# A change to a kernel

A Trainium2 kernel in Tile for eight cores. Each change is traced through the code before it is run; then its result is given, and at the end why.

## The inputs

From the reference program:

~~~python
kernel_name = 'mk_sandwich_d1_jaxref_r4_da796e'
~~~

The reference program's inputs, by name, type and shape, before any split over the cores:

~~~text
L0_attn_x: bfloat16 [8, 512, 512]
L0_attn_w_attn: bfloat16 [512, 1536]
L0_attn_b_attn: bfloat16 [1536]
L0_attn_w_proj: bfloat16 [512, 512]
L0_attn_b_proj: bfloat16 [512]
L0_ffn_w_fc: bfloat16 [2048, 512]
L0_ffn_w_proj: bfloat16 [512, 2048]
~~~

## The kernel

This version passes the check below.

~~~python
from contextlib import ExitStack
from concourse import mybir, bass
from concourse.libnrt import PhysicalAddress, get_dma_mask_from_physical, logical_to_physical_core_id
BF = mybir.dt.bfloat16
F32 = mybir.dt.float32
I32 = mybir.dt.int32
ACT = mybir.ActivationFunctionType
ALU = mybir.AluOpType
AX = mybir.AxisListType
ET = mybir.EngineType
T, E, H, HD, F = 512, 512, 16, 32, 2048
NT = T // 128
NE = E // 128
BUSY = (ET.PE, ET.Activation, ET.DVE, ET.Pool)
GROUPS = [list(range(8))]
ROOT_E = 22.625
V_SCALE = ROOT_E / E ** 0.5
def input_shard_spec():
    a = ("core_a", "core_b", "hbm")
    return {
        "L0_attn_x": (a, None, None),
        "L0_ffn_w_fc": (a, None),
        "L0_ffn_w_proj": (None, a),
    }
def kernel(tc, ins, outs):
    nc = tc.nc
    out = outs[0]
    V, S, G, PE = nc.vector, nc.scalar, nc.gpsimd, nc.tensor
    with ExitStack() as es:
        sb = es.enter_context(tc.sbuf_pool(name="sb", bufs=1))
        wk = es.enter_context(tc.sbuf_pool(name="wk", bufs=3))
        ps = es.enter_context(tc.psum_pool(name="ps", bufs=1))
        xin = ins["L0_attn_x"][0].rearrange("(i p) e -> p i e", p=128)
        wa = ins["L0_attn_w_attn"].rearrange("(c p) (w e) -> p c w e", p=128, w=3)
        x = [sb.tile([128, E], BF, name=f"x{i}") for i in range(NT)]
        wqk = [sb.tile([128, NE, 2, 256], BF, name=f"wqk{k}") for k in range(2)]
        wfc = sb.tile([128, 2, E], BF, name="wfc")
        wpj = sb.tile([128, NE, 256], BF, name="wpj")
        wv = sb.tile([128, NE, E], BF, name="wv")
        wo = sb.tile([128, NE, E], BF, name="wo")
        nc.sync.dma_start(out=x[0][:], in_=xin[:, 0, :])
        nc.sync.dma_start(out=x[1][:], in_=xin[:, 1, :])
        nc.sync.dma_start(out=wqk[0][:, :, 0, :], in_=wa[:, :, 0, 0:256])
        nc.sync.dma_start(out=wqk[0][:, :, 1, :], in_=wa[:, :, 1, 0:256])
        nc.sync.dma_start(out=wfc[:], in_=ins["L0_ffn_w_fc"].rearrange("(q p) d -> p q d", p=128))
        nc.sync.dma_start(out=wpj[:], in_=ins["L0_ffn_w_proj"].rearrange("(c p) h -> p c h", p=128))
        nc.sync.dma_start(out=wv[:], in_=wa[:, :, 2, :])
        nc.sync.dma_start(out=x[2][:], in_=xin[:, 2, :])
        nc.sync.dma_start(out=x[3][:], in_=xin[:, 3, :])
        nc.sync.dma_start(out=wqk[1][:, :, 0, :], in_=wa[:, :, 0, 256:512])
        nc.sync.dma_start(out=wqk[1][:, :, 1, :], in_=wa[:, :, 1, 256:512])
        nc.sync.dma_start(out=wo[:], in_=ins["L0_attn_w_proj"].rearrange("(c p) e -> p c e", p=128))
        ba = ins["L0_attn_b_attn"]
        bv = sb.tile([128, E], BF, name="bv")
        bqk_r = sb.tile([8, 128], BF, name="bqk_r")
        bo = sb.tile([128, E], BF, name="bo")
        es.enter_context(tc.manual_schedule(engines={ET.PE, ET.Activation, ET.DVE, ET.Pool}))
        wsrc = sb.tile([128, 512], BF, name="wsrc")
        V.memset(wsrc[:], 0.0)
        V.memset(bo[:], 0.0)
        ident = sb.tile([128, 128], BF, name="ident")
        G.memset(ident[:], 0.0)
        G.affine_select(ident[:], ident[:], [[-1, 128]], ALU.not_equal, 1.0, base=0, channel_multiplier=1)
        nhalf = sb.tile([128, 8], F32, name="nhalf")
        G.memset(nhalf[:], -0.5)
        G.dma_start(out=bv[:], in_=ba[1024:1536].partition_broadcast(128))
        G.dma_start(out=bqk_r[:], in_=ba[0:1024].rearrange("(g p) -> g p", p=128))
        ones_f = sb.tile([128, 128], F32, name="ones_f")
        ones_b = sb.tile([128, 128], BF, name="ones_b")
        vaug = sb.tile([128, NT, H, HD + 1], BF, name="vaug")
        hT = [sb.tile([128, 16, 128], BF, name=f"hT{j}") for j in range(NT)]
        S.activation(nhalf[:, 4:8], nhalf[:, 0:4], ACT.Exp)
        warm = ps.tile([128, 512], F32, name="warm", tag="mm", bufs=2)
        for _ in range(10):
            PE.matmul(warm[:], lhsT=wsrc[:, 0:128], rhs=wsrc[:], start=True, stop=True)
        def rsqrt(dst, src):
            G.tensor_tensor(dst, src, nhalf[:, 0:src.shape[-1]], ALU.pow)
        def rsqrt_plus(dst, src, eps):
            v = wk.tile([128, 1], F32, name="v")
            V.tensor_scalar(v[:], src, eps, None, ALU.add)
            rsqrt(dst, v[:])
        def transpose4(src4, tag="av"):
            t = ps.tile([128, 4, 128], BF, name="tp", tag=tag, bufs=2)
            for c in range(4):
                PE.transpose(t[:, c, :], src4(c), ident[:])
            return t
        xnT = sb.tile([128, NE, T], BF, name="xnT")
        mv = sb.tile([128, NT, 2], F32, name="mv1")
        ve = sb.tile([128, NT], F32, name="ve1")
        r1 = [sb.tile([128, 1], F32, name=f"r1_{k}") for k in range(NT)]
        xsum = sb.tile([128, 2], F32, name="xsum")
        junk = sb.tile([128, 1024], BF, name="junk")
        xn = {}
        def ln_stats(i):
            st = wk.tile([128, 6], F32, name="st")
            V.bn_stats(st[:], x[i][:])
            V.bn_aggr(mv[:, i, :], st[:])
            rsqrt_plus(r1[i][:], mv[:, i, 1:2], 1e-5)
        def ln_stats_act(i):
            S.activation(junk[:, 0:E], x[i][:], ACT.Copy, accum_out=xsum[:, 0:1])
            S.activation(junk[:, 0:E], x[i][:], ACT.Square, accum_out=xsum[:, 1:2])
        def ln_stats_act2(i):
            V.tensor_scalar(mv[:, i, 0:1], xsum[:, 0:1], 1.0 / E, None, ALU.mult)
            m2 = wk.tile([128, 1], F32, name="m2")
            V.scalar_tensor_tensor(m2[:], mv[:, i, 0:1], 1.0, mv[:, i, 0:1], ALU.mult, ALU.mult)
            V.tensor_scalar(mv[:, i, 1:2], xsum[:, 1:2], 1.0 / E, 1e-5, ALU.mult, ALU.add)
            V.tensor_tensor(ve[:, i:i + 1], mv[:, i, 1:2], m2[:], ALU.subtract)
            rsqrt(r1[i][:], ve[:, i:i + 1])
        def ln_apply(i):
            xn[i] = wk.tile([128, E], BF, name="xn", bufs=4)
            V.tensor_scalar(xn[i][:], x[i][:], mv[:, i, 0:1], r1[i][:], ALU.subtract, ALU.mult)
        mean23 = sb.tile([128, 2], F32, name="mean23")
        r23 = sb.tile([128, 2], F32, name="r23")
        v23 = sb.tile([128, 2], F32, name="v23")
        sq3 = sb.tile([128, 2], F32, name="sq3")
        def ln_sums3():
            S.activation(junk[:, 0:E], x[3][:], ACT.Copy, accum_out=sq3[:, 0:1])
            S.activation(junk[:, 0:E], x[3][:], ACT.Square, accum_out=sq3[:, 1:2])
        def ln_stats2():
            st = wk.tile([128, 6], F32, name="st")
            V.bn_stats(st[:], x[2][:])
            m = wk.tile([128, 2], F32, name="m")
            V.bn_aggr(m[:], st[:])
            V.tensor_scalar(v23[:, 0:1], m[:, 1:2], 1e-5, None, ALU.add)
            V.tensor_copy(mean23[:, 0:1], m[:, 0:1])
        def ln_stats3():
            V.tensor_scalar(mean23[:, 1:2], sq3[:, 0:1], 1.0 / E, None, ALU.mult)
            m2 = wk.tile([128, 1], F32, name="m2")
            V.tensor_tensor(m2[:], mean23[:, 1:2], mean23[:, 1:2], ALU.mult)
            V.tensor_scalar(v23[:, 1:2], sq3[:, 1:2], 1.0 / E, 1e-5, ALU.mult, ALU.add)
            V.tensor_tensor(v23[:, 1:2], v23[:, 1:2], m2[:], ALU.subtract)
            rsqrt(r23[:], v23[:])
        def ln_apply23(i):
            xn[i] = wk.tile([128, E], BF, name="xn", bufs=4)
            V.tensor_scalar(xn[i][:], x[i][:], mean23[:, i - 2:i - 1], r23[:, i - 2:i - 1], ALU.subtract, ALU.mult)
        def x_T(i, copy, tag="av"):
            t = transpose4(lambda c: xn[i][:, c * 128:(c + 1) * 128], tag)
            copy(xnT[:, :, i * 128:(i + 1) * 128], t[:])
        def v_proj(i):
            p = ps.tile([128, E], F32, name="mm", tag="mm", bufs=2)
            for c in range(NE):
                PE.matmul(p[:], lhsT=xnT[:, c, i * 128:(i + 1) * 128], rhs=wv[:, c, :], start=c == 0, stop=c == NE - 1)
            V.scalar_tensor_tensor(vaug[:, i, :, 0:HD], p[:].rearrange("p (h d) -> p h d", d=HD), V_SCALE,
                                   bv[:].rearrange("p (h d) -> p h d", d=HD), ALU.mult, ALU.add)
        asum = sb.tile([128, 2], F32, name="asum")
        every_s = sb.tile([128, 8, 2], F32, name="every_s")
        bqk = sb.tile([128, 4, 2], F32, name="bqk")
        w1r = sb.tile([128, NE, 256], BF, name="w1r")
        w2r = sb.tile([128, 2, E], BF, name="w2r")
        with tc.collective(replica_groups=GROUPS, shared_outs=[every_s[:]], sems=1) as cc:
            ln_stats_act(1)
            ln_stats(0)
            ln_stats_act2(1)
            ln_apply(0)
            ln_apply(1)
            G.dma_start(out=bo[0:1, :], in_=ins["L0_attn_b_proj"][:].rearrange("(o e) -> o e", o=1))
            G.memset(vaug[:, :, :, HD:HD + 1], ROOT_E)
            G.memset(ones_f[:], 1.0)
            G.memset(ones_b[:], 1.0)
            x_T(0, S.copy)
            x_T(1, V.tensor_copy)
            tb = ps.tile([128, 8], BF, name="tb", tag="av", bufs=2)
            PE.transpose(tb[:], bqk_r[:], ident[0:8, 0:8])
            V.tensor_copy(bqk[:], tb[:].rearrange("p (w g) -> p g w", w=2))
            V.tensor_scalar(bv[:], bv[:], V_SCALE, None, ALU.mult)
            S.activation(junk[:], wfc[:].rearrange("p c o -> p (c o)"), ACT.Abs, accum_out=asum[:, 0:1])
            S.activation(junk[:], wpj[:].rearrange("p c o -> p (c o)"), ACT.Abs, accum_out=asum[:, 1:2])
            cc.remote_dma_broadcast_einops(every_s[:], asum[:], remote_sem=cc.sems[0], repeat="R p f -> S p R f")
            cc.wait_inc(cc.sems[0], 16, acquire=[every_s[:]])
        qk = [sb.tile([128, 4, 2, 256], BF, name=f"qk{k}") for k in range(2)]
        O = [sb.tile([128, 2, E], BF, name=f"O{j}") for j in range(2)]
        ri_all = sb.tile([128, 8, 2, 4], F32, name="ri_all")
        def qk_proj(half, g):
            p = ps.tile([128, 2, 256], F32, name="mm", tag="mm", bufs=2)
            for which in range(2):
                w = wqk[g // 2][:, :, which, (g % 2) * 128:(g % 2 + 1) * 128]
                for c in range(NE):
                    PE.matmul(p[:, which, :], lhsT=w[:, c, :], rhs=xnT[:, c, half * 256:half * 256 + 256], start=c == 0, stop=c == NE - 1)
            V.tensor_tensor(qk[half][:, g], p[:], bqk[:, g, :].unsqueeze(2).to_broadcast([128, 2, 256]), ALU.add)
        def qk_first():
            ps_ = [ps.tile([128, 2, 256], F32, name="mm", tag="mm", bufs=2) for _ in range(2)]
            for i in range(2):
                for g in range(2):
                    for which in range(2):
                        for c in range(NE):
                            PE.matmul(ps_[g][:, which, i * 128:i * 128 + 128], lhsT=wqk[0][:, c, which, g * 128:g * 128 + 128],
                                      rhs=xnT[:, c, i * 128:i * 128 + 128], start=c == 0, stop=c == NE - 1)
            for g in range(2):
                V.tensor_tensor(qk[0][:, g], ps_[g][:], bqk[:, g, :].unsqueeze(2).to_broadcast([128, 2, 256]), ALU.add)
        class Quad:
            def __init__(self, g, half):
                self.g, self.half = g, half
                self.q0 = half * 256
                tiles = [(i, max(self.q0, i * 128)) for i in range(2 * half + 2)]
                self.chunks = [tiles] if half == 0 else [tiles[0:2], tiles[2:4]]
                self.pt = {}
            def scores(self, n):
                g, q0 = self.g, self.q0
                sc = [ps.tile([128, 2, 512], F32, name="sc", tag="sc", bufs=2) for _ in range(2)]
                off = 0
                for i, t0 in self.chunks[n]:
                    w = q0 + 256 - t0
                    for h in range(4):
                        a = 32 * h
                        PE.matmul(sc[h // 2][:, h % 2, off:off + w], lhsT=qk[i // 2][a:a + 32, g, 1, (i % 2) * 128:(i % 2 + 1) * 128],
                                  rhs=qk[self.half][a:a + 32, g, 0, t0 - q0:256], start=True, stop=True, tile_position=(a, 0))
                    off += w
                for pr in range(2):
                    p = wk.tile([128, 2, 512], BF, name="pt", bufs=6)
                    S.activation(p[:, :, 0:off], sc[pr][:, :, 0:off], ACT.Exp)
                    o = 0
                    for i, t0 in self.chunks[n]:
                        self.pt[pr, i] = (p, o, t0)
                        o += q0 + 256 - t0
                    if off < 512:
                        m = p[:].rearrange("p h (c b t) -> p h c b t", c=2, b=2)[:, :, :, 0, :]
                        G.affine_select(m, m, [[0, 2], [0, 2], [1, 128]], ALU.is_ge, 0.0, base=0, channel_multiplier=-1)
            def values(self, out=True):
                g, half = self.g, self.half
                bank = ps.tile([128, 512], F32, name="av", tag="av", bufs=2)
                av = bank[:, 0:8 * HD + 8].rearrange("p (j h d) -> p j h d", j=2, h=4)
                for h in range(4):
                    for jj in range(2):
                        j = 2 * half + jj
                        for i in range(j + 1):
                            p, o, t0 = self.pt[h // 2, i]
                            o += j * 128 - t0
                            PE.matmul(av[:, jj, h, :], lhsT=p[:, h % 2, o:o + 128], rhs=vaug[:, i, 4 * g + h, :], start=i == 0, stop=i == j)
                self.av = av
                if out:
                    self.out()
            def out(self):
                g, half, av = self.g, self.half, self.av
                ri = ri_all[:, half * 4 + g]
                V.reciprocal(ri, av[:, :, :, HD])
                V.tensor_tensor(O[half][:, :, 128 * g:128 * g + 128].rearrange("p j (h d) -> p j h d", d=HD), av[:, :, :, 0:HD],
                                ri.unsqueeze(3).to_broadcast([128, 2, 4, HD]), ALU.mult)
        cnt = sb.tile([128, 1], F32, name="cnt")
        flag = sb.tile([1, 1], I32, name="flag")
        def count_safe():
            lo = wk.tile([128, 64], F32, name="lo", bufs=1)
            f = ri_all[:].rearrange("p u j h -> p (u j h)")
            V.tensor_scalar(lo[:], f, 2.0 ** -60, None, ALU.is_gt)
            V.scalar_tensor_tensor(lo[:], f, 2.0 ** 60, lo[:], ALU.is_lt, ALU.mult, accum_out=cnt[:])
        def set_flag():
            n = ps.tile([1, 1], F32, name="n", tag="av", bufs=2)
            PE.matmul(n[:], lhsT=cnt[:], rhs=ones_f[:, 0:1], start=True, stop=True)
            V.tensor_scalar(flag[:], n[:], 64.0 * 128 - 0.5, None, ALU.is_lt)
        def attention_true_max():
            for h in range(H):
                g, a = h // 4, 32 * (h % 4)
                for j in range(NT):
                    w = (j + 1) * 128
                    sc = ps.tile([128, 512], F32, name="sc1", tag="av", bufs=2)
                    for i in range(j + 1):
                        PE.matmul(sc[:, i * 128:(i + 1) * 128], lhsT=qk[j // 2][a:a + 32, g, 0, (j % 2) * 128:(j % 2 + 1) * 128],
                                  rhs=qk[i // 2][a:a + 32, g, 1, (i % 2) * 128:(i % 2 + 1) * 128], start=True, stop=True, tile_position=(a, 0))
                    s = wk.tile([128, E], F32, name="zz", bufs=2)
                    V.tensor_copy(s[:, 0:w], sc[:, 0:w])
                    G.affine_select(s[:, w - 128:w], s[:, w - 128:w], [[-1, 128]], ALU.is_ge, -3e38, base=0, channel_multiplier=1)
                    nm = wk.tile([128, 1], F32, name="nmu")
                    V.tensor_reduce(nm[:], s[:, 0:w], axis=AX.X, op=ALU.max)
                    V.tensor_scalar(nm[:], nm[:], -1.0, None, ALU.mult)
                    p = wk.tile([128, 2, 512], BF, name="pt", bufs=6)
                    S.activation(p[:, 0, 0:w], s[:, 0:w], ACT.Exp, bias=nm[:])
                    t = ps.tile([128, 4, 128], BF, name="tp", tag="av", bufs=2)
                    for i in range(j + 1):
                        PE.transpose(t[:, i, :], p[:, 0, i * 128:(i + 1) * 128], ident[:])
                    V.tensor_copy(p[:, 1, 0:w], t[:].rearrange("p i t -> p (i t)")[:, 0:w])
                    av = ps.tile([128, HD + 1], F32, name="av1", tag="av", bufs=2)
                    for i in range(j + 1):
                        PE.matmul(av[:], lhsT=p[:, 1, i * 128:(i + 1) * 128], rhs=vaug[:, i, h, :], start=i == 0, stop=i == j)
                    ri = wk.tile([128, 1], F32, name="mu2")
                    V.reciprocal(ri[:], av[:, HD:HD + 1])
                    V.tensor_scalar(O[j // 2][:, j % 2, h * HD:(h + 1) * HD], av[:, 0:HD], ri[:], None, ALU.mult)
        gam = sb.tile([128, 2], F32, name="gam")
        ig2 = sb.tile([128, 1], F32, name="ig2")
        thr = sb.tile([128, 2], F32, name="thr")
        nthr = sb.tile([128, 2], F32, name="nthr")
        w1m = sb.tile([128, 1024], BF, name="w1m")
        w2m = sb.tile([128, 1024], BF, name="w2m")
        csm = sb.tile([128, 4], F32, name="csm")
        w1T = sb.tile([128, 8, 1024], BF, name="w1T")
        w2T = sb.tile([128, 8, 1024], BF, name="w2T")
        cs8 = sb.tile([128, 8, 4], F32, name="cs8")
        csb = sb.tile([128, E], F32, name="csb")
        def w_transposes(n):
            if n < 2:
                t = transpose4(lambda c: wfc[:, n, c * 128:(c + 1) * 128])
                V.tensor_copy(w1r[:, :, n * 128:(n + 1) * 128], t[:])
            else:
                q = n - 2
                t = transpose4(lambda c: wpj[:, c, q * 128:(q + 1) * 128])
                V.tensor_copy(w2r[:, q, :].rearrange("p (c o) -> p c o", o=128), t[:])
        tot = sb.tile([128, 2], F32, name="tot")
        def totals():
            V.tensor_reduce(tot[:], every_s[:].rearrange("p r f -> p f r"), axis=AX.X, op=ALU.add)
        def gammas():
            pg = ps.tile([128, 2], F32, name="pg", tag="av", bufs=2)
            PE.matmul(pg[:], lhsT=ones_f[:], rhs=tot[:], start=True, stop=True)
            V.tensor_scalar(gam[:], pg[:], 1.0 / (F * E), None, ALU.mult)
            V.tensor_scalar(thr[:], gam[:], 1e-6, 0.5, ALU.add, ALU.mult)
            V.tensor_scalar(nthr[:], thr[:], -1.0, None, ALU.mult)
        def inv_gamma():
            V.tensor_scalar(ig2[:], gam[:, 1:2], gam[:, 1:2], 1e5, ALU.mult, ALU.mult)
            V.reciprocal(ig2[:], ig2[:])
        def ternary(k, src, dst):
            f = src[:].rearrange("p c o -> p (c o)")
            lt = wk.tile([128, 1024], BF, name="lt", bufs=1)
            V.tensor_scalar(lt[:], f, nthr[:, k:k + 1], None, ALU.is_lt)
            V.scalar_tensor_tensor(dst[:], f, thr[:, k:k + 1], lt[:], ALU.is_gt, ALU.subtract)
        def my_colsum():
            pc = ps.tile([128, 4], F32, name="pc", tag="av", bufs=2)
            for c in range(4):
                for q in range(2):
                    PE.matmul(pc[:, c:c + 1], lhsT=w2m[:, q * 512 + c * 128:q * 512 + c * 128 + 128], rhs=ones_b[:, 0:1], start=q == 0, stop=q == 1)
            V.tensor_copy(csm[:], pc[:])
        cs = sb.tile([128, 4], F32, name="cs")
        cs_hi = sb.tile([128, 4], BF, name="cs_hi")
        cs_lo = sb.tile([128, 4], BF, name="cs_lo")
        def colsum_parts():
            V.tensor_reduce(cs[:], cs8[:].rearrange("p r c -> p c r"), axis=AX.X, op=ALU.add)
            V.tensor_copy(cs_hi[:], cs[:])
            V.tensor_tensor(cs_lo[:], cs[:], cs_hi[:], ALU.subtract)
        def colsum():
            pcs = ps.tile([128, 2, E], F32, name="sc", tag="sc", bufs=2)
            for c in range(4):
                for n, part in enumerate((cs_hi, cs_lo)):
                    PE.matmul(pcs[:, 0, c * 128:(c + 1) * 128], lhsT=part[:, c:c + 1].to_broadcast([128, 128]), rhs=ident[:], start=n == 0, stop=n == 1)
            V.tensor_copy(csb[:], pcs[:, 0, :])
        x1 = [sb.tile([128, E], F32, name=f"x1_{j}") for j in range(NT)]
        nmr = [sb.tile([128, 1], F32, name=f"nmr{j}") for j in range(NT)]
        x2 = [sb.tile([128, E], BF, name=f"x2_{j}") for j in range(NT)]
        oT = [sb.tile([128, NE, 128], BF, name=f"oT{j}") for j in range(NT)]
        x2T = [sb.tile([128, NE, 128], BF, name=f"x2T{j}") for j in range(NT)]
        def stats(src):
            st = wk.tile([128, 6], F32, name="st")
            V.bn_stats(st[:], src)
            m = wk.tile([128, 2], F32, name="m")
            V.bn_aggr(m[:], st[:])
            return m
        pj = {}
        def bridge(j, tag="mm"):
            t = transpose4(lambda c: O[j // 2][:, j % 2, c * 128:(c + 1) * 128])
            V.tensor_copy(oT[j][:], t[:])
            yield
            if j not in pj:
                pj[j] = ps.tile([128, E], F32, name="mm", tag=tag, bufs=2)
            p = pj[j]
            for c in range(NE):
                PE.matmul(p[:], lhsT=oT[j][:, c, :], rhs=wo[:, c, :], start=c == 0, stop=False)
            PE.matmul(p[:], lhsT=ones_b[:], rhs=bo[:], start=False, stop=True)
            yield
            m = stats(p[:])
            r = wk.tile([128, 1], F32, name="r")
            rsqrt_plus(r[:], m[:, 1:2], 1e-5)
            yield
            V.scalar_tensor_tensor(x1[j][:], p[:], r[:], x[j][:], ALU.mult, ALU.add)
            V.scalar_tensor_tensor(nmr[j][:], m[:, 0:1], -1.0, r[:], ALU.mult, ALU.mult)
            m = stats(x1[j][:])
            v = wk.tile([128, 1], F32, name="v")
            V.tensor_scalar(v[:], m[:, 1:2], 1.0 + 1e-6, 1e-11, ALU.mult, ALU.add)
            r = wk.tile([128, 1], F32, name="r")
            rsqrt(r[:], v[:])
            yield
            V.tensor_scalar(x2[j][:], x1[j][:], m[:, 0:1], r[:], ALU.subtract, ALU.mult)
            yield
            t = transpose4(lambda c: x2[j][:, c * 128:(c + 1) * 128])
            V.tensor_copy(x2T[j][:], t[:])
            yield
        w1v = w1T[:].rearrange("p r (c q o) -> p r c q o", c=NE, q=2)
        w2v = w2T[:].rearrange("p r (q o) -> p r q o", q=2)
        res = [sb.tile([128, E], BF, name=f"res{j}") for j in range(NT)]
        h2 = {}
        def ffn1_up(j, k0, dst):
            for kk in range(4):
                k = k0 + kk
                for c in range(NE):
                    PE.matmul(dst[:, kk * 128:(kk + 1) * 128], lhsT=w1v[:, k // 2, c, k % 2, :], rhs=x2T[j][:, c, :], start=c == 0, stop=c == NE - 1)
        def gelu(j, k0, n, src):
            S.activation(hT[j][:, k0:k0 + n, :], src, ACT.Gelu, scale=gam[:, 0:1])
        def ffn1(j, half):
            sc = ps.tile([128, 2, 512], F32, name="sc", tag="sc", bufs=2)
            for q in range(2):
                ffn1_up(j, half * 8 + q * 4, sc[:, q, :])
            gelu(j, half * 8, 8, sc[:].rearrange("p b (k t) -> p (b k) t", t=128))
        def squares(j, halves=(0, 1)):
            if j not in h2:
                h2[j] = wk.tile([128, 16, 128], BF, name="h2", bufs=2)
            for half in halves:
                S.activation(h2[j][:, half * 8:half * 8 + 8, :], hT[j][:, half * 8:half * 8 + 8, :], ACT.Square)
        addends = {}
        pairs = [[sb.tile([128, 2, 128], BF, name=f"pair{j}_{w}") for w in range(2)] for j in range(NT)]
        scratch = {V: junk[:].rearrange("p (n t) -> p n t", t=128), G: w1r[:].rearrange("p c (q t) -> p (c q) t", t=128)}
        def fold(j, w, engine, n=16):
            t = src = (hT, h2)[w][j]
            addends[j, w] = [pairs[j][w][:, k, :] for k in range(2)] + [src[:, k, :] for k in range(n, 16)]
            while n > 2:
                n //= 2
                d = scratch[engine] if n > 2 else pairs[j][w]
                engine.tensor_tensor(d[:, 0:n, :], t[:, 0:n, :], t[:, n:2 * n, :], ALU.add)
                t = d
        acc = {}
        pre = {}
        def sums(j):
            steps = sums_steps(j)
            next(steps)
            next(steps)
            return steps
        def sums_steps(j):
            gr = []
            for w in range(2):
                parts = addends[j, w]
                gr.append(ps.tile([128, 1], F32, name="gr", tag="av", bufs=2))
                for n, part in enumerate(parts):
                    PE.matmul(gr[w][:], lhsT=part, rhs=ones_b[:, 0:1], start=n == 0, stop=n == len(parts) - 1)
                if w == 0:
                    yield
            g1, g2 = gr
            nmu = wk.tile([128, 1], F32, name="nmu")
            mu2 = wk.tile([128, 1], F32, name="mu2")
            v = wk.tile([128, 1], F32, name="vh")
            e2 = wk.tile([128, 1], F32, name="e2")
            acc[j, 0] = nmu, e2
            yield
            V.tensor_scalar(nmu[:], g1[:], -1.0 / F, None, ALU.mult)
            yield
            V.tensor_scalar(mu2[:], nmu[:], nmu[:], -1e-6, ALU.mult, ALU.add)
            yield
            V.scalar_tensor_tensor(v[:], g2[:], 1.0 / F, mu2[:], ALU.mult, ALU.subtract)
            yield
            V.tensor_scalar(e2[:], v[:], ig2[:], None, ALU.mult)
            yield
        CUT = {NT - 1: [(0, 384), (384, 512)]}
        def product(j, part=None, ks=range(16)):
            cuts = CUT.get(j, [(0, E)])
            if (j, 1) not in acc:
                acc[j, 1] = [ps.tile([128, E], F32, name="mm", tag="mm", bufs=2) for _ in cuts]
            for i, (a, b) in enumerate(cuts):
                if part in (None, i):
                    for k in ks:
                        PE.matmul(acc[j, 1][i][:, 0:b - a], lhsT=hT[j][:, k, :], rhs=w2v[:, k // 2, k % 2, a:b], start=k == 0, stop=k == 15)
        def exact(j):
            S.activation(x1[j][:], x1[j][:], ACT.Identity, bias=nmr[j][:])
        def finish(j, prepare, meanwhile=None):
            next(prepare)
            if j == NT - 1:
                for _ in prepare:
                    pass
            nmu, e2 = acc[j, 0]
            cuts = CUT.get(j, [(0, E)])
            z = wk.tile([128, E], F32, name="z", bufs=2)
            st = wk.tile([128, len(cuts), 6], F32, name=f"st{len(cuts)}", bufs=2)
            for i, (a, b) in enumerate(cuts):
                V.scalar_tensor_tensor(z[:, a:b], csb[:, a:b], nmu[:], acc[j, 1][i][:, 0:b - a], ALU.mult, ALU.add)
                next(prepare, None)
                next(prepare, None)
                V.bn_stats(st[:, i, :], z[:, a:b])
                next(prepare, None)
            m = wk.tile([128, 2], F32, name="m")
            V.bn_aggr(m[:], st[:])
            g = wk.tile([128, 1], F32, name="g")
            rsqrt_plus(g[:], m[:, 1:2], e2[:])
            V.tensor_scalar(z[:], z[:], m[:, 0:1], None, ALU.subtract)
            if meanwhile:
                meanwhile()
            w = E if j < NT - 1 else E // 2
            for a in range(0, E, w):
                V.scalar_tensor_tensor(res[j][:, a:a + w], z[:, a:a + w], g[:], x1[j][:, a:a + w], ALU.mult, ALU.add)
        A = [Quad(g, 0) for g in range(4)]
        B = [Quad(g, 1) for g in range(4)]
        br = [bridge(j) for j in range(NT)]
        step = lambda j: next(br[j])
        qk_first()
        w_transposes(0)
        w_transposes(1)
        A[0].scores(0)
        v_proj(0)
        ln_sums3()
        w_transposes(2)
        w_transposes(3)
        v_proj(1)
        ln_stats2()
        A[1].scores(0)
        ln_stats3()
        qk_proj(0, 2)
        A[0].values()
        ln_apply23(2)
        ln_apply23(3)
        qk_proj(0, 3)
        A[2].scores(0)
        A[1].values(out=False)
        x_T(2, V.tensor_copy, "mm")
        x_T(3, V.tensor_copy)
        A[1].out()
        A[3].scores(0)
        totals()
        qk_proj(1, 0)
        gammas()
        A[2].values()
        v_proj(2)
        B[0].scores(0)
        A[3].values()
        qk_proj(1, 1)
        step(0)
        ternary(0, w1r, w1m)
        v_proj(3)
        B[0].scores(1)
        with tc.collective(replica_groups=GROUPS, shared_outs=[w1T[:], w2T[:], cs8[:]], sems=3) as cc:
            cc.remote_dma_broadcast_einops(w1T[:], w1m[:], remote_sem=cc.sems[0], repeat="R p f -> S p R f")
            cc.wait_inc(cc.sems[0], 16, acquire=[w1T[:]])
            step(1)
            step(0)
            B[1].scores(0)
            step(0)
            B[0].values()
            step(0)
            qk_proj(1, 2)
            B[1].scores(1)
            step(1)
            step(1)
            B[2].scores(0)
            step(0)
            qk_proj(1, 3)
            B[1].values(out=False)
            step(0)
            B[1].out()
            B[2].scores(1)
            early = [ps.tile([128, 512], F32, name="mm", tag="mm", bufs=2) for _ in range(2)]
            ffn1_up(0, 0, early[1][:])
            step(1)
            step(1)
            B[3].scores(0)
            B[2].values()
            ffn1_up(0, 4, early[0][:])
            B[3].scores(1)
            step(1)
            ternary(1, w2r, w2m)
            gelu(0, 0, 4, early[1][:].rearrange("p (k t) -> p k t", t=128))
            gelu(0, 4, 4, early[0][:].rearrange("p (k t) -> p k t", t=128))
            ffn1(0, 1)
            squares(0)
            B[3].values()
            my_colsum()
            cc.remote_dma_broadcast_einops(w2T[:], w2m[:], remote_sem=cc.sems[1], repeat="R p f -> S p R f")
            cc.remote_dma_broadcast_einops(cs8[:], csm[:], remote_sem=cc.sems[2], repeat="R p f -> S p R f")
            cc.wait_inc(cc.sems[1], 16, acquire=[w2T[:]])
            cc.wait_inc(cc.sems[2], 16, acquire=[cs8[:]])
        count_safe()
        up10 = ps.tile([128, 2, 512], F32, name="sc", tag="sc", bufs=2)
        ffn1_up(1, 0, up10[:, 0, :])
        step(2)
        step(3)
        ffn1_up(1, 4, up10[:, 1, :])
        gelu(1, 0, 8, up10[:].rearrange("p b (k t) -> p (b k) t", t=128))
        fold(0, 0, G)
        fold(0, 1, V)
        step(2)
        inv_gamma()
        set_flag()
        step(3)
        step(2)
        step(3)
        ffn1(1, 1)
        unsafe = nc.values_load(flag[0:1, 0:1], min_val=0, max_val=1, engines=BUSY)
        step(2)
        step(3)
        step(2)
        step(3)
        squares(1)
        product(0)
        colsum_parts()
        fold(1, 0, G)
        with tc.If(unsafe != 0, preferred_fallthrough_block=True):
            attention_true_max()
            pj.clear()
            for j in range(NT):
                for _ in bridge(j, "av"):
                    pass
            for j in range(2):
                ffn1(j, 0)
                ffn1(j, 1)
                squares(j)
                fold(j, 0, V)
                if j == 0:
                    fold(j, 1, V)
            product(0)
        for j in range(NT):
            exact(j)
        product(1)
        step(2)
        step(3)
        colsum()
        sum0 = sums(0)
        fold(1, 1, V)
        every = [sb.tile([128, 8, E], BF, name=f"every{j}") for j in range(NT)]
        ov = out.rearrange("b (j p) e -> p b j e", p=128)
        pieces = [(j, 0, E) for j in range(NT - 1)] + [(NT - 1, 0, E // 2), (NT - 1, E // 2, E)]
        with tc.collective(replica_groups=GROUPS, shared_outs=[e[:] for e in every], sems=len(pieces)) as cc:
            def send(n):
                todo = pieces[n:] if n == NT - 1 else pieces[n:n + 1]
                for arm in tc.SwitchCoreId([ET.Pool, ET.SP]):
                    rank = arm.logical % 8
                    chip = arm.logical - rank
                    phys = [logical_to_physical_core_id(chip + k, arm.node_id_4, trn_type="TRN2") for k in range(8)]
                    masks = [get_dma_mask_from_physical(phys[k], phys[0]) for k in range(8)]
                    if rank:
                        pa = PhysicalAddress.from_phys(phys[0], node_id=arm.node_id_4)
                        for k, (j, c0, c1) in enumerate(todo, n):
                            cc.remote_dma(every[j][:, rank, c0:c1], res[j][:, c0:c1], remote_sem=cc.sems[k], pid=pa.pnc, routing_id=pa.rid,
                                          dma_engine_mask=masks[rank])
                    else:
                        if n == 0:
                            cc.wait_entry_barrier(synchronizes=[every[j][:] for j in range(NT)])
                        j = todo[0][0]
                        nc.sync.dma_start(out=ov[:, 0, j, :], in_=res[j][:])
                        for k, (j, c0, c1) in enumerate(todo, n):
                            cc.wait_inc(cc.sems[k], sum(bin(m).count("1") for m in masks[1:]), acquire=[every[j][:, :, c0:c1]])
                            nc.sync.dma_start(out=ov[:, 1:8, j, c0:c1], in_=every[j][:, 1:8, c0:c1])
            finish(0, sum0)
            send(0)
            ffn1(2, 0)
            squares(2, [0])
            ffn1(2, 1)
            squares(2, [1])
            fold(2, 0, G)
            sum1 = sums(1)
            product(2)
            finish(1, sum1, lambda: fold(2, 1, V))
            send(1)
            ffn1(3, 0)
            squares(3, [0])
            sum2 = sums(2)
            ffn1(3, 1)
            fold(3, 0, G, 8)
            squares(3, [1])
            finish(2, sum2, lambda: fold(3, 1, V, 8))
            send(2)
            product(3, 0, range(8))
            sum3 = sums_steps(3)
            next(sum3)
            product(3, 0, range(8, 12))
            next(sum3)
            product(3, 0, range(12, 16))
            product(3, 1)
            finish(3, sum3)
            send(3)
~~~

## The check

Each version is built for the chip and then run in the instruction-level simulator with its race detector on. The run must end, and the outputs must be finite and agree with the reference within bounds. A version can fail by a data race, a semaphore race, a deadlock, NaN or inf, wrong values, a read of memory that it has not written, or a refusal by the build. The simulator fills memory that was never written with NaN and refuses most reads of bytes that still belong to an earlier tile. Tile gives a tile its slot at its first write; tiles of one tag take their slots in the order in which the code first writes them, while other ready work may be reordered; a deadlock over slots is found when the kernel is built.

## Change 1, to the kernel above

~~~diff
--- before.py
+++ after.py
@@ -76,9 +76,7 @@
         def rsqrt(dst, src):
             G.tensor_tensor(dst, src, nhalf[:, 0:src.shape[-1]], ALU.pow)
         def rsqrt_plus(dst, src, eps):
-            v = wk.tile([128, 1], F32, name="v")
-            V.tensor_scalar(v[:], src, eps, None, ALU.add)
-            rsqrt(dst, v[:])
+            G.tensor_scalar(dst, src, eps, -0.5, ALU.add, ALU.pow)
         def transpose4(src4, tag="av"):
             t = ps.tile([128, 4, 128], BF, name="tp", tag=tag, bufs=2)
             for c in range(4):
~~~

### Trace

1. The diff has one hunk, in `rsqrt_plus(dst, src, eps)`. Three lines go: the `v` tile from `wk` (tag "v", bufs=3), the DVE `V.tensor_scalar(v[:], src, eps, None, ALU.add)`, and the call `rsqrt(dst, v[:])`, which ran `G.tensor_tensor(dst, v, nhalf[:, 0:1], ALU.pow)`. One line comes: `G.tensor_scalar(dst, src, eps, -0.5, ALU.add, ALU.pow)` on GpSimd. No semaphore, PSUM tag or pool is declared anew.

2. Callers. `ln_stats(i)` calls `rsqrt_plus(r1[i][:], mv[:, i, 1:2], 1e-5)`, reached once with i=0. `bridge` calls `rsqrt_plus(r[:], m[:, 1:2], 1e-5)` for j=0..3, and again in the `If` body. `finish` calls `rsqrt_plus(g[:], m[:, 1:2], e2[:])` for j=0..3. So `eps` is a float in two places and a [128,1] F32 tile in the third.

3. Is a source in PSUM, which GpSimd cannot read? `mv` is `sb.tile([128, NT, 2], F32)`; `m` in `stats` is `wk.tile([128, 2], F32, name="m")`, and `m` in `finish` likewise. `stats(p[:])` reads PSUM only by `V.bn_stats`. `e2` is `wk.tile([128, 1], F32, name="e2")`. All are SBUF, so the PSUM rule is not touched.

4. Operand mix in `finish`: scalar1 is a pointer `e2[:]`, scalar2 the immediate -0.5. The passing code has the same mix on DVE in `V.tensor_scalar(mu2[:], nmu[:], nmu[:], -1e-6, ALU.mult, ALU.add)`. On GpSimd the printed code has no `tensor_scalar`. The Trainium skill, in "GPSIMD Engine Reference", describes the cores as running elementwise kernels in software and speaks of one-input work at roughly line rate; it gives no list of ALU ops per instruction form. `ALU.pow` itself already runs on this engine in `G.tensor_tensor(dst, src, nhalf[...], ALU.pow)`. Nothing printed makes the form illegal: shapes are [128,1] in, [128,1] out, F32 throughout.

5. Arithmetic. Old: (src+eps) rounded to fp32, then raised to nhalf. `nhalf[:, 0:1]` is -0.5 from `G.memset(nhalf[:], -0.5)`; the `S.activation` writes only columns 4:8. New: op0 add eps, op1 pow -0.5, in that order, giving (src+eps)^-0.5. For variance 1.0 and eps 1e-5 both give about 0.999995. A swapped order would need reversed arguments, which are absent. In `finish`, e2 is positive in ordinary data (variance plus 1e-6, times 1/(gamma²·1e5)... ), and is the same base as before, so no new NaN source arises.

6. Correction to step 5 on e2: `mu2 = nmu*nmu - 1e-6`, `v = g2/F - mu2`, which is variance + 1e-6; `ig2 = 1/(gam²·1e5)`. For 1e-6 to turn into 1e-11 requires the factor 1e-5, and that is what 1/1e5 supplies. The product is unchanged by the diff.

7. Ordering of new reads. GpSimd now reads `m[:, 1:2]`, `mv[:, 0, 1:2]` and `e2` straight after DVE writes. Does anything order them? Tile derives the semaphores from tile accesses, including DVE to GpSimd; formerly it did so for `v`. `e2` is written in `sums_steps` at the last yield: for `finish`, `next(prepare)` first passes nmu; for j<3 then two nexts after the z op give mu2 and v, and the next after `bn_stats` gives e2. For j=3 the loop drains all first. So `e2` is written before `rsqrt_plus` in every trip.

8. Slot life. `m` has bufs=3 and a GpSimd reader now extends its release. Can that close a cycle? The readers of `m` already include later DVE ops (`nmr` in `bridge`, `z` subtract in `finish`). A fourth `m` waits on the GpSimd op, which waits only on `bn_aggr` and `e2`, both earlier in DVE order. GpSimd queue entries ahead of it, such as `fold(1, 0, G)`, depend on earlier ACT work. No backward edge forms.

9. Tag "v" keeps users in `bridge`: `v = wk.tile([128, 1], F32, name="v")`. The removal lowers its rotations, so no slot becomes scarcer. `rsqrt` remains in use there, in `ln_stats_act2` and in `ln_stats3`, so `nhalf` stays live.

10. Cross-core concern on GpSimd: each Q7 core serves its own 16 partitions ("GPSIMD Engine Reference"), and input and output share partitions. No other core's bytes are read.

11. Weighing: the riskiest new access is the GpSimd read of `e2[:]` as pointer scalar, closed by the F32 SBUF tile `e2 = wk.tile([128, 1], F32, name="e2")` and its write before the call. The leftover doubt is a build rule on `tensor_scalar` with pow on GpSimd, which no printed line shows. A pass is forecast.

Verdict before the run: it passes the check (chance of passing: 83 in 100).

### Result

The version was refused by the build.

~~~text
AssertionError: tensor_scalar on nc.gpsimd: op0=add and op1=pow must each be one of bypass, add, subtract, mult, max, min, is_equal, is_gt, is_ge, is_le, is_lt, the Pool engine's TENSOR_SCALAR op set (neuron-cc: NCC_IXCG966 "Instruction engine check failed (Pool)"; a bit-vector op pair is a Vector-engine-only form there, NCC_IBIR766). not_equal and the bit-vector ops run on nc.vector.tensor_scalar; divide, pow, mod and abs_max on neither engine's tensor_scalar
~~~

## Trying a fix

The build refuses `tensor_scalar on nc.gpsimd` with `op0=add and op1=pow`: both ops must belong to the Pool set listed, and pow does not. The line that the change added, `G.tensor_scalar(dst, src, eps, -0.5, ALU.add, ALU.pow)`, is the only such call printed. Its op0, add, is in the set; only op1 breaks the rule. The message says that pow runs on neither engine's tensor_scalar, so moving this form to DVE would fail too. The kernel's accepted route to pow is `rsqrt`, a GpSimd `tensor_tensor` with `nhalf` as exponent. A repair can supply the power by that form while the sum stays on GpSimd, without the `v` tile and the DVE step. Adding into `dst` and then calling `rsqrt(dst, dst)` does this at one place for all three callers.

~~~diff
--- before.py
+++ after.py
@@ -77,5 +77,6 @@
             G.tensor_tensor(dst, src, nhalf[:, 0:src.shape[-1]], ALU.pow)
         def rsqrt_plus(dst, src, eps):
-            G.tensor_scalar(dst, src, eps, -0.5, ALU.add, ALU.pow)
+            G.tensor_scalar(dst, src, eps, None, ALU.add)
+            rsqrt(dst, dst)
         def transpose4(src4, tag="av"):
             t = ps.tile([128, 4, 128], BF, name="tp", tag=tag, bufs=2)
~~~

The remaining `tensor_scalar` carries only add, which the message allows, and pow returns to the `tensor_tensor` form already used. New is the in-place power on a [128,1] F32 tile: each Q7 core reads only partitions it wrote, and `fold` on GpSimd already works in place. The pointer scalar `e2[:]` on GpSimd is untried here and the main doubt. No slot count grows, and the GpSimd waits lead only to earlier DVE writes. A pass is likely. Chance of passing: 88 in 100.

The patched version passed the check.

The run confirms that an add alone builds as a GpSimd `tensor_scalar`, `e2[:]` included, and that the in-place `rsqrt(dst, dst)` passes; the patched version was not run on a chip. The patch cures the fault, giving up the single fused instruction for two. `rsqrt_plus` serves every caller, so no other place needs mending. "the GpSimd waits lead only to earlier DVE writes" is false: a reused `r` or `g` slot also waits for DVE reads, and queued folds wait on ScalarE.

## Why change 1 failed

Which operations are legal depends on the engine and the instruction form together, and the rule comes from the build's message. Before the change, the add ran on DVE into `v`. The power ran as `G.tensor_tensor(dst, src, nhalf[:, 0:src.shape[-1]], ALU.pow)`, a form that the build accepts, so the operation set of the Pool engine's `tensor_scalar` was never asked about.

On a chip. The build refuses this version, so no program exists and nothing reaches a chip.

The trace in hindsight. Step 4 went wrong. It observed that "On GpSimd the printed code has no `tensor_scalar`" and then closed with "Nothing printed makes the form illegal". It carried `ALU.pow` over from `tensor_tensor` to `tensor_scalar`, and took DVE's pointer-plus-immediate line as support for another engine.

The printed code held a hint: every `pow` goes through `G.tensor_tensor` against `nhalf`, a tile filled with -0.5 by `G.memset(nhalf[:], -0.5)`. A constant tile for a constant exponent suggests that the immediate form was unavailable. That is a hint, not proof; the list itself appears only in the message. Step 11 named this very doubt, yet the chance stayed at 83.

Step 11 ranked the GpSimd read of `e2[:]` as the riskiest access. The patched version keeps that read and passes, so the read was not the fault. Steps 5 and 6 concern the arithmetic and the value of e2, which the refusal does not turn on. Step 8 says that the GpSimd op "waits only on `bn_aggr` and `e2`"; that is false, since its write of a reused `r` or `g` slot also waits for the DVE reads of the slot's earlier tile. Those reads come earlier in the code, so no cycle follows. The slot, ordering and PSUM steps do not bear on the failure.

To carry over. When a change fuses operations into one instruction, check each operation against the set allowed for that engine and that instruction form. `pow` working in GpSimd's `tensor_tensor` does not make it legal in `tensor_scalar`.
